# A change to a kernel

A Trainium2 kernel in raw Bass. Each change is traced through the code before it is run; then its result is given, and at the end why.

## The inputs

From the reference program:

~~~python
kernel_name = 'mk_sandwich_d2_jaxref_r8_92eb59'
~~~

The reference program's inputs, by name, type and shape:

~~~text
L0_attn_resid: float32 [4, 512, 128]
L0_attn_W_Q: float32 [32, 128, 32]
L0_attn_W_K: float32 [32, 128, 32]
L0_attn_W_V: float32 [256, 128, 1]
L0_attn_W_O: float32 [256, 1, 128]
L0_attn_b_Q: float32 [32, 32]
L0_attn_b_K: float32 [32, 32]
L0_attn_b_V: float32 [256, 1]
L0_attn_virtual_k: float32 [16, 32, 32]
L0_attn_virtual_v: float32 [16, 256, 1]
L0_ffn_wqkv: float32 [2, 128, 1536]
L0_ffn_q_scale: float32 [2, 64]
L0_ffn_k_scale: float32 [2, 64]
L0_ffn_wo: float32 [2, 512, 128]
L0_ffn_ln_g: float32 [2, 128]
L0_ffn_ln_b: float32 [2, 128]
L0_ffn_w1: float32 [2, 128, 682]
L0_ffn_b1: float32 [2, 682]
L0_ffn_w2: float32 [2, 341, 128]
L0_ffn_b2: float32 [2, 128]
L1_attn_gamma: float32 [128]
L1_attn_beta: float32 [128]
L1_attn_Wq: float32 [128, 128]
L1_attn_Wk: float32 [128, 128]
L1_attn_Wv: float32 [128, 128]
L1_attn_Wr: float32 [128, 128]
L1_attn_u_bias: float32 [16, 8]
L1_attn_v_bias: float32 [16, 8]
L1_attn_Wo: float32 [128, 128]
L1_attn_bo: float32 [128]
L1_attn_rel_pos_emb: float32 [1251, 128]
L1_ffn_w_gate: int32 [384, 128]
L1_ffn_w_up: int32 [384, 128]
L1_ffn_w_down: int32 [128, 384]
~~~

## The kernel

This version passes the check below. Parts that the changes do not touch are left out, as marked.

~~~python
from contextlib import ExitStack
import numpy as np
import concourse.bass as bass
from concourse import mybir
ALU = mybir.AluOpType
ACT = mybir.ActivationFunctionType
AX = mybir.AxisListType
F32 = mybir.dt.float32
F32R = mybir.dt.float32r
BF16 = mybir.dt.bfloat16
I32 = mybir.dt.int32
P = 128
B, N, D = 4, 512, 128
# ... lines 14 to 17 left out
AH, AD, AR, AV = 32, 32, 8, 16
GH = P // AD
AG = AH // GH
KN = N + AV
PITCH = N + AV
NB = 2
# ... lines 24 to 34 left out
class Store:
# ... lines 36 to 41 left out
    def sems(self, *names):
        return [self.sem(n) for n in names]
def clear(nc, sems):
    nums = sorted(s.num for s in sems)
    starts = [n for n in nums if n - 1 not in nums]
    ends = [n + 1 for n in nums if n + 1 not in nums]
    for first, end in zip(starts, ends):
        nc.all_engine_barrier(sems_to_clear=range(first, end))
def causal_attention(nc, X, zd, sd, ps, c, d):
    with ExitStack() as ctx:
# ... lines 52 to 60 left out
        with ExitStack() as ctx0:
# ... lines 62 to 66 left out
            st = s0.sb("st", [P, TT, 6])
            mv = s0.sb("mv", [P, TT, 2])
            rstd = s0.sb("rstd", [P, TT])
            names = (x_in, w_in, m_in, stats, stats_done, pow_done, xn_done, xt_done, xt_used, zeroed, vv_in, x0_done,
                     v_ready, v_done) = s0.sems(
                *"x_in w_in m_in stats stats_done pow_done xn_done xt_done xt_used zeroed vv_in x0_done v_ready v_done".split())
            with nc.Block() as block:
                @block.sync
# ... lines 75 to 84 left out
                @block.gpsimd
# ... lines 86 to 89 left out
                @block.vector
                def _(v):
                    v.wait_ge(x_in, 16)
                    for t in range(TT):
                        nc.vector.bn_stats(st[:, t, :], X[:, t, :]).then_inc(stats, 1)
                    v.wait_ge(stats, TT)
                    for t in range(TT):
                        nc.vector.bn_aggr(mv[:, t, :], st[:, t, :]).then_inc(stats, 1)
                    v.wait_ge(stats, 2 * TT)
                    nc.vector.tensor_scalar(mv[:, :, 1], mv[:, :, 1], EPS, None, ALU.add).then_inc(stats_done, 1)
                    v.wait_ge(pow_done, 1)
                    for t in range(TT):
                        if t >= 2:
                            v.wait_ge(xt_done, t - 1)
                        nc.vector.tensor_scalar(xn[:, t % 2, :], X[:, t, :], mv[:, t, 0:1], rstd[:, t:t + 1],
                                                ALU.subtract, ALU.mult).then_inc(xn_done, 1)
                    v.wait_ge(w_in, 32)
                    for n in range(TT + B):
                        v.wait_ge(v_ready, n + 1)
                        if n < TT:
                            r = P - AV if n % NT == NT - 1 else P
                            nc.vector.tensor_tensor(V[0:r, n // NT, n % NT, :], ps[0:r, 4 + n % 2, 0:AH * AR], bv[0:r],
                                                    ALU.add).then_inc(v_done, 1)
                        else:
                            for h in range(GH):
                                r = slice(32 * h, 32 * h + 32)
                                cols = slice(AR * h, AR * h + AR)
                                nc.vector.tensor_tensor(
                                    V0[r, n - TT], ps[r, 4 + n % 2, 0:AH * AR].rearrange("p (g c) -> p g c", g=AG)[:, :, cols],
                                    bv[r].rearrange("p (g c) -> p g c", g=AG)[:, :, cols], ALU.add).then_inc(v_done, 1)
                @block.tensor
                def _(pe):
                    for t in range(TT):
                        pe.wait_ge(xn_done, t + 1)
                        if t >= 4:
                            pe.wait_ge(xt_used, t - 3)
                        nc.tensor.transpose(ps[:, t % 4, 0:P], xn[:, t % 2, :], c["ident"][:]).then_inc(xt_done, 1)
                    pe.wait_ge(w_in, 32)
                    pe.wait_ge(xt_used, TT)
                    pe.wait_ge(x0_done, B)
                    for n in range(TT + B):
                        if n >= 2:
                            pe.wait_ge(v_done, n - 1 if n - 2 < TT else TT + GH * (n - 1 - TT))
                        if n < TT:
                            r = P - AV if n % NT == NT - 1 else P
                            nc.tensor.matmul(ps[0:r, 4 + n % 2, 0:AH * AR], xnT[:, P * n + AV:P * n + AV + r], wv[:],
                                             start=True, stop=True).then_inc(v_ready, 1)
                        else:
                            lhs = x0[:, n - TT].rearrange("p h k -> p (h k)")
                            nc.tensor.matmul(ps[:, 4 + n % 2, 0:AH * AR], lhs, wv[:],
                                             start=True, stop=True).then_inc(v_ready, 1)
                @block.scalar
                def _(act):
                    act.wait_ge(zeroed, 1)
                    for t in range(TT):
                        act.wait_ge(xt_done, t + 1)
                        if t % NT == 0:
                            first = ps[:, t % 4, 0:AV].rearrange("p (o k) -> p o k", o=1).to_broadcast([P, GH, AV])
                            nc.scalar.copy(x0[:, t // NT, :, 0:AV], first).then_inc(x0_done, 1)
                        nc.scalar.copy(xnT[:, P * t:P * t + P], ps[:, t % 4, 0:P]).then_inc(xt_used, 1)
            clear(nc, names)
        attention_groups(nc, s, zd, sd, ps, c, d, xnT, V, V0, own, W, bias, vk, mask)
def attention_groups(nc, s, zd, sd, ps, c, d, xnT, V, V0, own, W, bias, vk, mask):
    STEPS = AG * B // NB
    U = NB * GH
    UNITS = STEPS * U
    SLOTS = 2 * GH
    SW = 32
    SCALE = AD ** -0.5
    Qst = [s.sb(f"Qst{i}", [P, GH, NB, N], F32R) for i in range(2)]
    Kst = [s.sb(f"Kst{i}", [P, GH, NB, KN], F32R) for i in range(2)]
    qh = s.sb("qh", [P, NB, N], F32R)
    ql = s.sb("ql", [P, NB, N], F32R)
    kh = s.sb("kh", [P, NB, KN], F32R)
    kl = s.sb("kl", [P, NB, KN], F32R)
    rot = s.sb("rot", [P, 4, N])
    Pm = s.sb("Pm", [P, 2, NT, PITCH])
    PT = s.sb("PT", [P, SLOTS, 10, P])
    P0 = s.sb("P0", [P, 2, NT, GH * 32])
    P0T = s.sb("P0T", [P, N])
    Vm = s.sb("Vm", [P, 2, NT, GH * SW])
    V0m = s.sb("V0m", [P, 2, GH * SW])
    zs = s.sb("zs", [P, 2, N])
    tab = s.sb("tab", [P, 2, N])
    nm = s.sb("nm", [P, 2, NT])
    names = (w0, w1, pj_ready, stt_done, added, hi_done, lo_done, s_ready, nm_ready, exp_done, t_done, evd, eva, pv_done,
             tab_in, pad_done, ones_done, p0_done, p0_tr, p0_ev, vm_done, z_ready, z_ev, z0, z1, bounced) = s.sems(
        *("w0 w1 pj_ready stt_done added hi_done lo_done s_ready nm_ready exp_done t_done evd eva pv_done "
          "tab_in pad_done ones_done p0_done p0_tr p0_ev vm_done z_ready z_ev z0 z1 bounced").split())
    w_in, z_out = (w0, w1), (z0, z1)
    bounce = [[nc.dram_tensor(f"bounce{k}{m}", (2, P, KN), F32, kind="Internal").ap() for m in range(4)] for k in range(2)]
    stk = [s.sems(f"stk{k}0", f"stk{k}1") for k in range(2)]
    STK = 16 * 2 * 4
    PJ, O, SA, SC, TB = 0, 1, 2, 4, 5
    S_of = {3: 0, 2: 528, 1: 1024, 0: 1296}
    S = ps[:, SA:SC + 1, :].rearrange("p a n -> p (a n)")
    width = lambda qt: P * (qt + 1) + AV
    TBANK = [[(qt, 0) for qt in range(NT)], [(qt, 1) for qt in range(1, NT)], [(2, 2), (3, 2), (3, 3)]]
    KEYS = ((0, 4), (4, 7), (7, 9), (9, 10))
    PARTS = ((0, (1, 0)), (1, (3, 2)))
    buf = lambda st: st // 2 % 2
    filled = lambda st: STK * (st // 2 + 1)
    loaded = lambda st: 48 * (st // 4 + 1)
    with nc.Block() as block:
        @block.sync
        def _(sp):
            def weights(g):
                if g >= 2:
                    sp.wait_ge(stt_done, 8 * (2 * g - 2))
                    sp.wait_ge(lo_done, 4 * (2 * g - 2))
                k = g % 2
# ... lines 201 to 219 stand in the diff
                for h in range(GH):
                    r = GH * AR * g + AR * h
                    sp.dma_start(zd[b, r:r + AR, :], zs[SW * h:SW * h + AR, bb % 2, :]).then_inc(z_out[bb % 2], 16)
                    sp.dma_start(sd[b, GH * g + h:GH * g + h + 1, :], zs[SW * h + AR:SW * h + AR + 1, bb % 2, :])\
                        .then_inc(z_out[bb % 2], 16)
            weights(0)
# ... lines 226 to 238 stand in the diff
                store(bb)
            for k in range(2):
                sp.wait_ge(z_out[k], 16 * 2 * GH * STEPS)
        @block.gpsimd
        def _(pool):
            def add_pair(st, m):
                k = 4 * st + m
                pool.wait_ge(stt_done, 2 * k + 2)
                half = rot[:, 2 * (m % 2), :]
                nc.gpsimd.tensor_tensor(half, half, rot[:, 2 * (m % 2) + 1, :], ALU.add).then_inc(added, 1)
            def split_lo(st, m):
                k = 4 * st + m
                pool.wait_ge(hi_done, k + 1)
                hi, lo = ((qh, ql), (kh, kl))[m % 2]
                if k >= 4:
                    pool.wait_ge(bounced, 32 * (k - 3))
                ins = nc.gpsimd.tensor_tensor(lo[:, m // 2, 0:N], rot[:, 2 * (m % 2), :], hi[:, m // 2, 0:N].bitcast(F32),
                                              ALU.subtract)
                if m % 2:
                    ins = nc.gpsimd.tensor_tensor(kl[:, m // 2, N:KN], vk[:, buf(st), :], kh[:, m // 2, N:KN].bitcast(F32),
                                                  ALU.subtract)
                ins.then_inc(lo_done, 1)
            def first_keys(u):
                bb, h = u // GH, u % GH
                pool.wait_ge(exp_done, 4 * u + 4)
                if h == 0 and bb >= 2:
                    pool.wait_ge(p0_tr, bb - 1)
                nc.gpsimd.tensor_copy(P0[:, bb % 2, :, 32 * h:32 * h + AV], Pm[:, u % 2, :, 0:AV]).then_inc(p0_done, 1)
            for j, pad in enumerate((P0, Vm, V0m)):
                nc.gpsimd.memset(pad[:], 0.0).then_inc(pad_done, 1)
                pool.wait_ge(pad_done, j + 1)
            for m in range(4):
                add_pair(0, m)
                split_lo(0, m)
            for k in range(UNITS):
                st = k // U + 1
                if k % 2 == 1 and st < STEPS:
                    add_pair(st, k % U // 2)
                first_keys(k)
                if k % 2 == 1 and st < STEPS:
                    split_lo(st, k % U // 2)
        @block.tensor
        def _(pe):
            def project(st, n):
                k = 8 * st + n
                b = NB * (st % 2) + n // 4
                if k >= 1:
                    pe.wait_ge(stt_done, k)
                if st % 2 == 0 and n == 0:
                    pe.wait_ge(w_in[buf(st)], loaded(st))
                nc.tensor.matmul(ps[:, PJ, :], W[:, buf(st), n % 4, :], xnT[:, b * N:(b + 1) * N], start=True, stop=True)\
                    .then_inc(pj_ready, 1)
            def scores(u, part):
                st = u // U
                q, k = Qst[st % 2], Kst[st % 2]
                i, h = u % U // GH, u % GH
                if h == 0 and part == 0:
                    pe.wait_ge(stk[st % 2][i], filled(st))
                if u >= 1:
                    pe.wait_ge(nm_ready, 4 * (u - 1) + 2 + 2 * part)
                todo = (((1, ((0, 272),)), (0, ((0, 144),))), ((3, ((0, 512), (512, 16))), (2, ((0, 400),))))[part]
                for qt, pieces in todo:
                    for at, w in pieces:
                        lo = S_of[qt] + at
                        ins = nc.tensor.matmul(S[:, lo:lo + w], q[:, h, i, P * qt:P * qt + P], k[:, h, i, at:at + w],
                                               start=True, stop=True)
                ins.then_inc(s_ready, 1)
            def transposes(u, k):
                if k == 1:
# ... lines 308 to 326 stand in the diff
                    pe.wait_ge(vm_done, 2 * bb + 2)
                    pe.wait_ge(eva, 2 * GH * (bb + 1))
                    pe.wait_ge(evd, GH * (bb + 1))
                    if bb >= 1:
                        pe.wait_ge(z_ev, bb)
                for kt in kts:
                    a, z = KEYS[kt]
                    for h in range(GH):
                        ins = nc.tensor.matmul(ps[SW * h:SW * h + SW, O, P * kt:N], Vm[:, bb % 2, kt, SW * h:SW * h + SW],
                                               PT[:, (GH * bb + h) % SLOTS, a:z, :].rearrange("p j n -> p (j n)"),
                                               start=kt == 0, stop=False, skip_group_check=True)
                ins.then_inc(pv_done, 1)
            def first_values(bb):
                pe.wait_ge(p0_ev, bb + 1)
                nc.tensor.matmul(ps[:, O, :], V0m[:, bb % 2, :], P0T[:], start=False, stop=True, skip_group_check=True)\
                    .then_inc(z_ready, 1)
            for n in range(8):
                project(0, n)
            pe.wait_ge(ones_done, 4)
            for k in range(UNITS + 4):
                if k < UNITS:
                    scores(k, 0)
                if k >= 6 and k % GH == 2:
                    first_transposes((k - 6) // GH)
                if k < UNITS:
                    if k // U + 1 < STEPS:
                        project(k // U + 1, k % U)
                    scores(k, 1)
                if 1 <= k <= UNITS:
                    for part in (1, 2, 0):
                        transposes(k - 1, part)
                bb = (k - 5) // GH
                if k >= 5 and (k - 5) % GH < 3 and bb < UNITS // GH:
                    values(bb, ((0,), (1,), (2, 3))[(k - 5) % GH])
                    if (k - 5) % GH == 2:
                        first_values(bb)
        @block.vector
        def _(v):
            def rotate_half(st, n):
                k = 8 * st + n
                v.wait_ge(pj_ready, k + 1)
                if k >= 4:
                    v.wait_ge(lo_done, (k - 4) // 2 + 1)
                nc.vector.scalar_tensor_tensor(rot[:, n % 4, :], ps[:, PJ, :], bias[:, buf(st), n % 4:n % 4 + 1], tab[:, n % 2, :],
                                               ALU.add, ALU.mult).then_inc(stt_done, 1)
            def maxima(u, part):
                if part == 0 and u >= 2:
                    v.wait_ge(t_done, 3 * (u - 1))
                    v.wait_ge(p0_done, u - 1)
                v.wait_ge(s_ready, 2 * u + part + 1)
                for qt in PARTS[part][1]:
                    w = width(qt)
                    nc.vector.tensor_tensor_reduce(
                        out=Pm[:, u % 2, qt, 0:w], in0=S[:, S_of[qt]:S_of[qt] + w], in1=mask[:, N + AV - w:N + AV],
                        scale=-SCALE, scalar=-BIG, op0=ALU.add, op1=ALU.min, accum_out=nm[:, u % 2, qt:qt + 1]).then_inc(nm_ready, 1)
            def evacuate(u):
                v.wait_ge(t_done, 3 * u + 1)
                if u >= SLOTS:
                    v.wait_ge(pv_done, 3 * (u // GH - 2) + 2)
                nc.vector.tensor_copy(PT[:, u % SLOTS, 4:7, :].rearrange("p j n -> p (j n)"), ps[:, TB + 1, 0:3 * P])\
                    .then_inc(evd, 1)
            def first_evacuate(bb):
# ... lines 389 to 395 stand in the diff
                    v.wait_ge(z_ready, bb - 1)
                nc.vector.tensor_copy(
                    Vm[:, bb % 2].rearrange("p t (h x) -> p t h x", h=GH)[:, :, :, 0:AR],
                    V[:, b, :, g * GH * AR:(g + 1) * GH * AR].rearrange("p t (h r) -> p t h r", h=GH)).then_inc(vm_done, 1)
                nc.vector.tensor_tensor(V0m[:, bb % 2, :].rearrange("p (h x) -> p h x", h=GH)[:, :, 0:AR],
                                        V0[:, b, g, :].rearrange("p (o r) -> p o r", o=1).to_broadcast([P, GH, AR]),
                                        own[:].rearrange("p (h o) -> p h o", o=1).to_broadcast([P, GH, AR]),
                                        ALU.mult).then_inc(vm_done, 1)
            def outputs(bb):
                v.wait_ge(z_ready, bb + 1)
                if bb >= 2:
                    v.wait_ge(z_out[bb % 2], 16 * 2 * GH * (bb // 2))
                nc.vector.tensor_copy(zs[:, bb % 2, :], ps[:, O, :]).then_inc(z_ev, 1)
            v.wait_ge(tab_in, 16)
            v.wait_ge(w_in[0], 48)
            for n in range(8):
                rotate_half(0, n)
            v.wait_ge(pad_done, 3)
            for k in range(2):
                nc.vector.memset(Vm[:, k].rearrange("p t (h x) -> p t h x", h=GH)[:, :, :, AR:AR + 1], 1.0).then_inc(ones_done, 1)
                nc.vector.tensor_copy(V0m[:, k].rearrange("p (h x) -> p h x", h=GH)[:, :, AR], own[:]).then_inc(ones_done, 1)
            for k in range(UNITS + 5):
                if k < UNITS:
                    maxima(k, 0)
                if k >= 6 and k % GH == 2:
                    first_evacuate((k - 6) // GH)
                if k < UNITS:
                    if k // U + 1 < STEPS:
                        rotate_half(k // U + 1, k % U)
                    maxima(k, 1)
                    if k % GH == 2:
                        group_values(k // GH)
                if 1 <= k <= UNITS:
                    evacuate(k - 1)
                if k >= 8 and k % GH == 0:
                    outputs(k // GH - 2)
        @block.scalar
        def _(act):
            def split_hi(st, m):
                k = 4 * st + m
                act.wait_ge(added, k + 1)
                if k >= 4:
                    act.wait_ge(bounced, 32 * (k - 3))
                hi = (qh, kh)[m % 2]
                if m % 2:
                    if st % 2 == 0:
                        act.wait_ge(w_in[buf(st)], loaded(st))
                    nc.scalar.copy(kh[:, m // 2, N:KN], vk[:, buf(st), :])
                nc.scalar.copy(hi[:, m // 2, 0:N], rot[:, 2 * (m % 2), :]).then_inc(hi_done, 1)
            def exps(u):
                for part, tiles in PARTS:
                    act.wait_ge(nm_ready, 4 * u + 2 * part + 2)
                    for qt in tiles:
                        row = Pm[:, u % 2, qt, 0:width(qt)]
                        nc.scalar.activation(row, row, ACT.Exp, scale=-1.0, bias=nm[:, u % 2, qt:qt + 1]).then_inc(exp_done, 1)
            def evacuate(u):
                for order, (k, a, z) in enumerate(((2, 7, 10), (0, 0, 4))):
                    act.wait_ge(t_done, 3 * u + 2 + order)
                    if u >= SLOTS:
# ... lines 455 to 462 stand in the diff
                if k >= 1:
# ... lines 464 to 469 stand in the diff
    freq = np.concatenate([freq, freq])
    ang = (np.arange(N, dtype=np.float32)[:, None] / freq[None, :]).astype(np.float32)
    sign = np.where(np.arange(AD) < AD // 2, -1.0, 1.0)
    cos, sin = np.cos(ang).T, np.sin(ang).T * sign[:, None]
    t = np.stack([cos, sin], axis=1)
    return np.tile(t, (GH, 1, 1)).astype(np.float32)
def by_group(w):
    w = w.reshape(AG, GH, w.shape[1], w.shape[2]).transpose(0, 2, 1, 3)
    return w.reshape(AG, w.shape[1], -1)
def swap(w):
    return np.roll(w, w.shape[-1] // 2, axis=-1)
def arrays_of(i):
    a = {"x": i["L0_attn_resid"]}
    wq, wk, bq, bk = i["L0_attn_W_Q"], i["L0_attn_W_K"], i["L0_attn_b_Q"], i["L0_attn_b_K"]
    a["a_w"] = np.stack([by_group(w) for w in (wq, swap(wq), wk, swap(wk))], axis=2)
    a["a_b"] = np.stack([by_group(b[:, None, :])[:, 0] for b in (bq, swap(bq), bk, swap(bk))], axis=2)
    a["a_vk"] = by_group(i["L0_attn_virtual_k"].transpose(1, 0, 2)).reshape(AG, AV, P).transpose(0, 2, 1)
    a["a_vv"] = i["L0_attn_virtual_v"].reshape(AV, AH * AR)
    a["a_wv"] = i["L0_attn_W_V"].reshape(AH * AR, D).T
    a["a_bv"] = np.broadcast_to(i["L0_attn_b_V"].reshape(1, AH * AR), (P, AH * AR))
    a["a_wo"] = i["L0_attn_W_O"].reshape(2, P, D).transpose(1, 0, 2)
    a["a_sel"] = np.tile(np.repeat(np.eye(AH, dtype=np.float32), AR, axis=1).reshape(AH, 2, P), (B, 1, 1))
    a["a_tab"] = rope_tables()
    a["a_own"] = np.repeat(np.eye(GH, dtype=np.float32), AD, axis=0)
    a["ident"] = np.eye(P, dtype=np.float32)
    kk = np.arange(P)
    a["a_mask"] = np.concatenate([np.zeros((P, N + AV - P)), np.where(kk[None, :] > kk[:, None], BIG, 0.0)], axis=1).astype(np.float32)
    return a
class Norm:
    def __init__(self, s, name):
        self.st = s.sb(name + "_st", [P, NT, 6])
        self.mv = s.sb(name + "_mv", [P, NT, 2])
        self.rstd = s.sb(name + "_rstd", [P, NT])
        self.out = s.sb(name + "_out", [P, NT, D])
    def variance(self, nc, link, x, eps):
        for t in range(NT):
            link.add(nc.vector.bn_stats(self.st[:, t, :], x[:, t, :]))
        link.wait()
        for t in range(NT):
            link.add(nc.vector.bn_aggr(self.mv[:, t, :], self.st[:, t, :]))
        link.wait()
        return nc.vector.tensor_scalar(self.mv[:, :, 1], self.mv[:, :, 1], eps, None, ALU.add)
    def power(self, nc, c):
        return nc.gpsimd.tensor_tensor(self.rstd[:], self.mv[:, :, 1], c["mhalf"][:, 0:NT], ALU.pow)
    def apply(self, nc, link, out, x):
        for t in range(NT):
            link.add(nc.vector.tensor_scalar(out[:, t, :], x[:, t, :], self.mv[:, t, 0:1], self.rstd[:, t:t + 1],
                                             ALU.subtract, ALU.mult))
        link.wait()
FL, FH, FD = 2, 8, 64
FI = FH * FD
FW = 64
HID = int(D * 4 * 2 / 3)
HP = FH // 2
HC = 3
HW = HC * P
ONE = P - 32
FE = FD + 1
def local_layers(nc, X, zd, sd, ps, c, d, rw):
    with ExitStack() as ctx:
        s = Store(nc, ctx, "f")
        t = {
            "wqkv": s.sb("wqkv", [P, FL, 3 * FI]), "wo": s.sb("wo", [P, FL, 4, D]), "w1": s.sb("w1", [P, FL, 2, HW]),
            "w2": s.sb("w2", [P, FL, HC, D]), "b1": s.sb("b1", [P, FL, 2, HC]), "lgb": s.sb("lgb", [P, FL, 2]),
            "tab": s.sb("tab", [P, FL, 2, 2, NT, FD]), "band": s.sb("band", [P, 2, P]),
            "xb": s.sb("xb", [P, TT, D]), "hT": s.sb("hT", [P, B, N + 1]), "kT": s.sb("kT", [P, HP, B, FW + N]),
            "Vb": s.sb("Vb", [P, 4, FH, FE]), "Vs": s.sb("Vs", [P, 8, FH, FE]), "HT": s.sb("HT", [P, 2, HC, 2 * P]),
            "none": s.sb("none", [1, FW]),
        }
        with ExitStack() as ctx0:
            outputs_and_inputs(nc, Store(nc, ctx0, "o"), X, zd, sd, ps, c, d, t, rw)
        local_items(nc, s, X, ps, c, t)
def outputs_and_inputs(nc, s, X, zd, sd, ps, c, d, t, rw):
    wo = s.sb("wo", [P, 2, D])
    sel = s.sb("sel", [P, 2, P])
    z = s.sb("z", [P, B, 2, N])
    sums = s.sb("sums", [P, N])
    base = s.sb("base", [P, 2, 2, NT, FD])
    sc = s.sb("sc", [P, FL, 2, 2, FD])
    yn = s.sb("yn", [P, 2, NT, D])
    st = s.sb("st", [P, 2, B, NT, 6])
# ... lines 551 to 553 left out
    names = (s_in, w_in, sc_in, fw_in, rw_in, filled, tabbed, r_done, r_ready, z_done, y_ready, y_var, y_pow, y_shift, yn_done, x_done,
             f_var, f_pow, f_shift, xb_done, link_) = s.sems(
        *("s_in w_in sc_in fw_in rw_in filled tabbed r_done r_ready z_done y_ready y_var y_pow y_shift yn_done x_done "
          "f_var f_pow f_shift xb_done link").split())
    z_in = s.sems(*(f"z_in{b}" for b in range(B)))
    Y = 4
    with nc.Block() as block:
        @block.sync
        def _(sp):
# ... lines 563 to 568 left out
            for dst, src in ((base, "f_base"), (sc, "f_sc")):
                sp.dma_start(dst[:], d[src]).then_inc(sc_in, 16)
            for name in ("wqkv", "wo", "w1", "w2", "b1", "lgb", "band"):
                sp.dma_start(t[name][:], d["f_" + name]).then_inc(fw_in, 16)
            for dst, src in rw.tensors():
                sp.dma_start(dst[:], d["r_" + src]).then_inc(rw_in, 16)
            sp.wait_ge(fw_in, 7 * 16)
            sp.wait_ge(rw_in, 8 * 16)
        @block.tensor
# ... lines 578 to 602 left out
        @block.gpsimd
# ... lines 604 to 640 left out
        @block.scalar
# ... lines 642 to 660 left out
        @block.vector
# ... lines 662 to 720 left out
    clear(nc, [*names, *z_in])
# ... lines 722 to 726 left out
def local_items(nc, s, X, ps, c, tt):
# ... lines 728 to 742 left out
    on = s.sb("on", [P, 2, FI])
    oT = s.sb("oT", [P, 2, 4, P])
    hs = s.sb("hs", [P, 8, D])
    st = s.sb("st", [P, 4, 6])
# ... lines 747 to 755 left out
    names = (x_tr, hT_ev, qk_ready, v_ready, sq_done, v_ev, rope_done, add_done, sq_used, ss_done, rr_done, kmul_done,
             qkT_ready, qT_ev, kT_ev, s_ready, sm_done, exp_done, pt_ready, pt_ev, pv_done, on_done, oT_ready, oT_ev,
             y_ready, resid_done, var_done, pow_done, hn_done, hn_tr, hn_ev, up_ready, gelu_done, h_done, y2_ready, r2_done,
             fin_var, fin_pow, fin_done, link_) = s.sems(
        *("x_tr hT_ev qk_ready v_ready sq_done v_ev rope_done add_done sq_used ss_done rr_done kmul_done "
          "qkT_ready qT_ev kT_ev s_ready sm_done exp_done pt_ready pt_ev pv_done on_done oT_ready oT_ev "
          "y_ready resid_done var_done pow_done hn_done hn_tr hn_ev up_ready gelu_done h_done y2_ready r2_done "
          "fin_var fin_pow fin_done link").split())
    vs_in = s.sems("vs0", "vs1", "vs2", "vs3")
    hs_in = s.sems("hs0", "hs1", "hs2", "hs3")
# ... lines 766 to 777 left out
    with nc.Block() as block:
        @block.sync
# ... lines 780 to 805 left out
        @block.tensor
        def _(pe):
            def turn_x(i):
# ... lines 809 to 816 left out
                nc.tensor.transpose(ps[:, V, 0:P], xb[:, i.x, :], c["ident"][:]).then_inc(x_tr, 1)
            def project(i):
# ... lines 819 to 822 left out
                for j, bank in enumerate((Q, K, V)):
# ... lines 824 to 828 left out
            def turn_qk(i):
# ... lines 830 to 833 left out
                for j in range(2 * HP):
                    ins = nc.tensor.transpose(ps[:, S0 + j // HP, P * (j % HP):P * (j % HP) + P], R1[:, n % 2, P * j:P * j + P],
                                              c["ident"][:])
                ins.then_inc(qkT_ready, 1)
            def scores(i):
# ... lines 839 to 848 left out
                ins.then_inc(s_ready, 1)
            def turn_p(i, half):
# ... lines 851 to 856 left out
                for j in range(HP):
                    ins = nc.tensor.transpose(ps[:, T, P * j:P * j + P], Sm[:, n % 2, HP * half + j, :], c["ident"][:])
# ... lines 859 to 877 left out
            def turn_out(i):
                n = i.n
                pe.wait_ge(on_done, n + 1)
                for j in range(4):
                    ins = nc.tensor.transpose(ps[:, T, P * j:P * j + P], on[:, n % 2, P * j:P * j + P], c["ident"][:])
# ... lines 883 to 889 left out
            def turn_h(p, n):
                pe.wait_ge(hn_done, 2 * p + 2)
                pe.wait_ge(v_ev, min(n + 1, ITEMS))
                for j in range(2):
                    ins = nc.tensor.transpose(ps[:, V, P * j:P * j + P], hn[:, (2 * p + j) % 4, :], c["ident"][:])
# ... lines 895 to 952 left out
        @block.scalar
# ... lines 954 to 1033 left out
        @block.gpsimd
# ... lines 1035 to 1063 left out
        @block.vector
        def _(v):
# ... lines 1066 to 1096 left out
            def mask(i):
                n = i.n
                v.wait_ge(s_ready, n + 1)
# ... lines 1100 to 1194 left out
    clear(nc, [*names, *vs_in, *hs_in])
def xpos_tables():
# ... lines 1197 to 1207 left out
    a = np.stack([np.stack([cos * scale, cos / scale]), np.stack([sin * scale, sin / scale])])
    return a.reshape(2, 2, NT, P, FD).transpose(3, 0, 1, 2, 4).astype(np.float32)
def band_masks():
# ... lines 1211 to 1213 left out
    return np.stack([np.where(m, 0.0, -BIG) for m in (first, ok)], axis=1).astype(np.float32)
# ... lines 1215 to 1220 left out
def arrays_of_layers(i):
# ... lines 1222 to 1224 left out
    return {
# ... lines 1226 to 1230 left out
        "f_lgb": np.stack([i["L0_ffn_ln_g"], i["L0_ffn_ln_b"]], axis=-1).transpose(1, 0, 2),
        "f_sc": rows(np.stack([np.stack([qs, ks], 1), np.stack([swap(qs), swap(ks)], 1)], 1)),
# ... lines 1233 to 1260 left out
def relative_heads(nc, s, X, ps, c, d, rw, out):
    QUAD = RG * NT
    QUADS = B * RG
    STEPS = QUAD * QUADS
    PAIRS = STEPS // 2
# ... lines 1266 to 1303 left out
    names = (qv_done, qu_done, bd_ready, bd_ev, ac_ready, sx_done, exp_done, t_ready, t_ev, pv_done, rs_done, on_done, zeroed,
             vm_done, rs_tr, rs_ev, rs_ready, o_ev, y_ready, y_done, x_done, link_, var_, pow_,
             wgu_in, wd_in, w_done, gvar, gpow, gn_done, g_tr, gT_done, up_ready, g_done, h_done, hT_ready, hT_ev, gy_ready, ovar, opow,
     gx_done, stored,
     emb_ready, emb_ev, xvar, xpow, xn_done, x_tr, xT_done, q_ready, qu_ev, qv_ev, k_ready, k_ev, v_ready, v_ev) = s.sems(
        *("qv_done qu_done bd_ready bd_ev ac_ready sx_done exp_done t_ready t_ev pv_done rs_done on_done zeroed "
          "vm_done rs_tr rs_ev rs_ready o_ev y_ready y_done x_done link var pow "
          "wgu_in wd_in w_done gvar gpow gn_done g_tr gT_done up_ready g_done h_done hT_ready hT_ev gy_ready ovar opow "
          "gx_done stored "
          "emb_ready emb_ev xvar xpow xn_done x_tr xT_done q_ready qu_ev qv_ev k_ready k_ev v_ready v_ev").split())
    wr = s.sems(*(f"wr{k}" for k in range(BUFS)))
    rd = s.sems(*(f"rd{k}" for k in range(SCRATCH)))
    BDB, AC, TB, O = (0, 1, 7), 2, 4, 6
# ... lines 1317 to 1320 left out
    has = lambda n: 0 <= n < STEPS
# ... lines 1322 to 1327 left out
    with nc.Block() as block:
        @block.sync
# ... lines 1330 to 1356 left out
        @block.gpsimd
# ... lines 1358 to 1374 left out
        @block.tensor
        def _(pe):
# ... lines 1377 to 1380 left out
            def turn_x(b):
# ... lines 1382 to 1384 left out
                for t in range(NT):
                    ins = nc.tensor.transpose(ps[:, XB[b], P * t:P * t + P], xn[:, b, t, :], c["ident"][:])
# ... lines 1387 to 1426 left out
            def turn(n):
# ... lines 1428 to 1430 left out
                for j in range(NT):
                    ins = nc.tensor.transpose(ps[:, TB + n % 2, P * j:P * j + P], Sx[:, n // 2 % SCRATCH, n % 2, P * j:P * j + P],
                                              c["ident"][:])
                ins.then_inc(t_ready, 1)
            def values(quad, kt, half):
                b, r = quad // RG, quad % RG
                cols = slice(N // 2 * half, N // 2 * half + N // 2)
                if kt == 0 and half == 0:
                    pe.wait_ge(t_ev, QUAD * (quad + 1))
                    pe.wait_ge(vm_done, RG * (b + 1))
# ... lines 1441 to 1448 left out
            def finish(b, part):
                if part == 0:
                    pe.wait_ge(rs_done, b + 1)
                    pe.wait_ge(o_ev, b + 1)
                    for t in range(NT):
                        ins = nc.tensor.transpose(ps[0:RH, O, P * t:P * t + P], rs[:, t, :], c["ident"][:])
# ... lines 1455 to 1463 left out
            def turn_in(b):
# ... lines 1465 to 1467 left out
                for t in range(NT):
                    ins = nc.tensor.transpose(ps[:, XG[b], P * t:P * t + P], xn[:, b % (B - 1), t, :], c["ident"][:])
                ins.then_inc(g_tr, 1)
            def up(n):
                b, t = n // NT, n % NT
                if n == 0:
                    pe.wait_ge(w_done, 2)
                    pe.wait_ge(sx_done, STEPS)
# ... lines 1476 to 1484 left out
            def turn_h(n):
# ... lines 1486 to 1488 left out
                for k in range(GC):
                    ins = nc.tensor.transpose(ps[:, HTB, P * k:P * k + P], H[:, n % 2, P * k:P * k + P], c["ident"][:])
                ins.then_inc(hT_ready, 1)
            def down(n):
                b, t = n // NT, n % NT
                pe.wait_ge(hT_ev, n + 1)
                if n == 0:
                    pe.wait_ge(t_ev, STEPS)
# ... lines 1497 to 1511 left out
            for m in range(END):
# ... lines 1513 to 1526 left out
                if 0 <= quad < QUADS:
                    for piece, at_place in enumerate(spread(quad)):
# ... lines 1529 to 1544 left out
        @block.scalar
        def _(act):
# ... lines 1547 to 1560 left out
            def own_values(b, r):
# ... lines 1562 to 1567 left out
                nc.scalar.copy(Vm[:, b % 2, :, :, 40 * r:40 * r + RD],
                               V[:, b].rearrange("p t (g e) -> p t g e", g=RG)[:, :, :, RD * r:RD * r + RD]).then_inc(vm_done, 1)
# ... lines 1570 to 1630 left out
        @block.vector
        def _(v):
# ... lines 1633 to 1649 left out
            def mask(dst, src, quad, done, free, per):
# ... lines 1651 to 1655 left out
                nc.vector.tensor_scalar(dst[:, quad % 2, :], src[:, quad // RG, :], hm[:, quad % RG:quad % RG + 1], None,
# ... lines 1657 to 1666 left out
            def evacuate(n):
# ... lines 1668 to 1672 left out
                nc.vector.tensor_copy(PT[:, quad % 2, g, :, P * lt:P * lt + P],
                                      ps[:, TB + n % 2, :].rearrange("p (j n) -> p j n", j=NT)).then_inc(t_ev, 1)
# ... lines 1675 to 1779 left out
    clear(nc, [*names, *wr, *rd])
def arrays_of_rest(i):
    emb = i["L1_attn_rel_pos_emb"][MAX_LEN - (N - 1):MAX_LEN - (N - 1) + RW]
    p = np.arange(P)
    return {
        "r_w": np.stack([i["L1_attn_Wq"], i["L1_attn_Wk"], i["L1_attn_Wv"], i["L1_attn_Wr"]], axis=1),
        "r_gb": np.stack([i["L1_attn_gamma"], i["L1_attn_beta"]], axis=1),
        "r_uv": np.stack([i["L1_attn_u_bias"].reshape(P), i["L1_attn_v_bias"].reshape(P)], axis=1),
# ... lines 1788 to 1792 left out
        "g_wgu": np.stack([i["L1_ffn_w_gate"].T, i["L1_ffn_w_up"].T], axis=1),
        "g_wd": i["L1_ffn_w_down"].T.reshape(GC, P, D).transpose(1, 0, 2),
    }
def program(nc, d, out):
    with ExitStack() as ctx:
        s = Store(nc, ctx, "m")
        X = s.sb("X", [P, TT, D])
        c = {"ident": s.sb("ident", [P, P]), "mhalf": s.sb("mhalf", [P, 16])}
        ps = ctx.enter_context(nc.psum_tensor("ps", [P, 8, 512], F32))
        names = c_in, c_done = s.sems("c_in", "c_done")
        with nc.Block() as block:
            @block.sync
            def _(sp):
                sp.dma_start(c["ident"][:], d["ident"]).then_inc(c_in, 16)
                sp.wait_ge(c_in, 16)
            @block.vector
# ... lines 1809 to 1811 left out
        clear(nc, names)
# ... lines 1813 to 1830 left out
~~~

## The check

Each version is built for the chip and then run in the instruction-level simulator with its race detector on. The run must end, and the outputs must be finite and agree with the reference within bounds. A version can fail by a data race, a semaphore race, a deadlock, NaN or inf, wrong values, a read of memory that it has not written, or a refusal by the build. The simulator fills memory that was never written with NaN and refuses most reads of bytes that still belong to an earlier tile.

## Change 1, to the kernel above

~~~diff
--- before.py
+++ after.py
@@ -201,19 +201,13 @@
                 sp.dma_start(W[:, k], d["a_w"][g]).then_inc(w_in[k], 16)
                 sp.dma_start(bias[:, k], d["a_b"][g]).then_inc(w_in[k], 16)
                 sp.dma_start(vk[:, k], d["a_vk"][g]).then_inc(w_in[k], 16)
-            def stack(st, m):
+            def to_memory(st, m):
                 i, k = m // 2, 4 * st + m
                 width_ = (N, KN)[m % 2]
-                dst, halves = ((Qst, (qh, ql)), (Kst, (kh, kl)))[m % 2]
+                halves = ((qh, ql), (kh, kl))[m % 2]
                 for j, (src, made) in enumerate(zip(halves, (hi_done, lo_done))):
                     sp.wait_ge(made, k + 1)
                     sp.dma_start(bounce[st % 2][m][j, :, 0:width_], src[:, i].bitcast(F32)).then_inc(bounced, 16)
-                sp.wait_ge(bounced, 32 * (k + 1))
-                if st >= 2:
-                    sp.wait_ge(s_ready, 2 * (U * (st - 2) + GH * (i + 1)))
-                for block, j in enumerate(((0, 1, 0, 1), (0, 0, 1, 1))[m % 2]):
-                    sp.dma_start(dst[st % 2][32 * block:32 * block + 32, :, i].bitcast(F32),
-                                 bounce[st % 2][m][j, :, 0:width_].rearrange("(h c) n -> c h n", h=GH)).then_inc(stk[st % 2][i], 16)
             def store(bb):
                 g, b = bb // B, bb % B
                 sp.wait_ge(z_ev, bb + 1)
@@ -226,13 +220,13 @@
             sp.dma_start(tab[:], d["a_tab"]).then_inc(tab_in, 16)
             weights(1)
             for m in range(4):
-                stack(0, m)
+                to_memory(0, m)
             for st in range(STEPS):
                 if st % 2 == 1 and st // 2 + 2 < AG:
                     weights(st // 2 + 2)
                 for m in range(4):
                     if st + 1 < STEPS:
-                        stack(st + 1, m)
+                        to_memory(st + 1, m)
                     if m % 2 == 0 and 2 * st + m // 2 >= 2:
                         store(2 * st + m // 2 - 2)
             for bb in range(2 * STEPS - 2, 2 * STEPS):
@@ -308,19 +302,19 @@
                     pe.wait_ge(exp_done, 4 * u + 4)
                     if u >= 1:
                         pe.wait_ge(evd, u)
+                    if u >= GH and u % GH == 1:
+                        pe.wait_ge(p0_ev, u // GH)
                 elif u >= 1:
                     pe.wait_ge(eva, 2 * u - (1 if k == 2 else 0))
-                if k == 0 and u >= GH and u % GH == 1:
-                    pe.wait_ge(p0_ev, u // GH)
                 for j, (qt, kt) in enumerate(TBANK[k]):
                     at = AV + P * kt
                     ins = nc.tensor.transpose(ps[:, TB + k, P * j:P * j + P], Pm[:, u % 2, qt, at:at + P], c["ident"][:])
                 ins.then_inc(t_done, 1)
             def first_transposes(bb):
                 pe.wait_ge(p0_done, GH * (bb + 1))
-                pe.wait_ge(eva, 2 * min(GH * (bb + 1) + 1, UNITS))
+                pe.wait_ge(evd, min(GH * (bb + 1) + 1, UNITS))
                 for qt in range(NT):
-                    ins = nc.tensor.transpose(ps[:, TB, P * qt:P * qt + P], P0[:, bb % 2, qt, :], c["ident"][:])
+                    ins = nc.tensor.transpose(ps[:, TB + 1, P * qt:P * qt + P], P0[:, bb % 2, qt, :], c["ident"][:])
                 ins.then_inc(p0_tr, 1)
             def values(bb, kts):
                 if kts[0] == 0:
@@ -389,7 +383,7 @@
                 v.wait_ge(p0_tr, bb + 1)
                 if bb >= 1:
                     v.wait_ge(z_ready, bb)
-                nc.vector.tensor_copy(P0T[:], ps[:, TB, :]).then_inc(p0_ev, 1)
+                nc.vector.tensor_copy(P0T[:], ps[:, TB + 1, :]).then_inc(p0_ev, 1)
             def group_values(bb):
                 g, b = bb // B, bb % B
                 if bb >= 2:
@@ -455,8 +449,20 @@
                         act.wait_ge(pv_done, 3 * (u // GH - 2) + 3)
                     nc.scalar.copy(PT[:, u % SLOTS, a:z, :].rearrange("p j n -> p (j n)"), ps[:, TB + k, 0:P * (z - a)])\
                         .then_inc(eva, 1)
+            def stack(st, m):
+                i, k = m // 2, 4 * st + m
+                width_ = (N, KN)[m % 2]
+                dst = (Qst, Kst)[m % 2]
+                act.wait_ge(bounced, 32 * (k + 1))
+                if st >= 2:
+                    act.wait_ge(s_ready, 2 * (U * (st - 2) + GH * (i + 1)))
+                for block, j in enumerate(((0, 1, 0, 1), (0, 0, 1, 1))[m % 2]):
+                    act.dma_start(dst[st % 2][32 * block:32 * block + 32, :, i].bitcast(F32),
+                                  bounce[st % 2][m][j, :, 0:width_].rearrange("(h c) n -> c h n", h=GH)).then_inc(stk[st % 2][i], 16)
             for m in range(4):
                 split_hi(0, m)
+            for m in range(4):
+                stack(0, m)
             for k in range(UNITS + 1):
                 if k < UNITS:
                     exps(k)
@@ -464,6 +470,8 @@
                     evacuate(k - 1)
                 if k % 2 == 1 and k < UNITS and k // U + 1 < STEPS:
                     split_hi(k // U + 1, k % U // 2)
+                if k % 2 == 0 and k >= 4 and (k - 4) // U + 1 < STEPS:
+                    stack((k - 4) // U + 1, (k - 4) % U // 2)
     clear(nc, [*names, *stk[0], *stk[1]])
 def rope_tables():
     freq = (np.float32(10000.0) ** (np.arange(AD // 2, dtype=np.float32) / np.float32(AD / 2))).astype(np.float32)
~~~

### Trace

1. The diff, in order.
 - `stack` on sync becomes `to_memory`. It keeps the two DRAM writes per k that increment `bounced`, and loses `wait_ge(bounced, 32 * (k + 1))`, the `s_ready` wait and the four reads into Qst/Kst.
 - The sync calls are renamed.
 - `transposes`: the `p0_ev` wait moves from part 0 to part 1.
 - `first_transposes`: waits on `evd` instead of `eva`, and writes bank TB+1 instead of TB.
 - `first_evacuate` reads TB+1.
 - Scalar gains `stack`: waits on `bounced` and `s_ready`, then four DMAs into Qst/Kst incrementing `stk`.
 - Scalar calls it four times after the first `split_hi` calls, then at even k from 4.

2. Constants: GH = 128/32 = 4, AG = 8, STEPS = 8*4/2 = 16, U = 8, UNITS = 128. Banks: PJ 0, O 1, S 2 to 4, TB 5, TB+1 6, TB+2 7.

3. Does bank 6 carry two tenants at once? At PE k=6, `first_transposes(0)` waits `evd` >= min(5, 128) = 5. Iterations 1 to 5 have issued transposes(0..4, 1), and evd 5 means all five were copied out. It writes 512 columns, exactly one bank. The next bank-6 writer is transposes(5, 1): 5 >= 4 and 5 % 4 == 1, so it waits `p0_ev` >= 1, which comes from `nc.vector.tensor_copy(P0T[:], ps[:, TB + 1, :])`. At k=66, bb=15: evd >= 65 covers u=64, and transposes(65, 1) waits p0_ev >= 16. At k=126, bb=30: evd >= 125, then u=125 waits p0_ev 31. At k=130, bb=31: evd >= 128, and no transposes follow. Closed, and the vector reader of both tenants is one in-order engine.

4. Is a dependency lost on bank 5? P0 no longer touches it. Parts 2 and 0 keep `wait_ge(eva, 2 * u - (1 if k == 2 else 0))`, and `values` has its own `eva` and `evd` waits. P0T's write still waits `z_ready` >= bb. Nothing is lost.

5. Can the earlier `p0_ev` wait deadlock? PE at k=6 waits in transposes(5, 1) for first_evacuate(0). Vector reaches that after maxima(6, 0), which needs t_done 15 (transposes up to u=4), p0_done 5 and s_ready 13 (scores(6, 0), issued earlier in this PE iteration). Evacuate(4) ran in vector iteration 5, so evd 5 is reachable. No cycle.

6. Are the moved DMAs legal and placed in time? A plain copy from the Activation queue is HWDGE with no cast, since both sides are viewed as F32. Step 1 is needed by PE at scores(8, 0), which waits `stk[1][0]` >= 128. Scalar issues stack(1, 0) at k=4 and stack(1, 1) at k=6, eight DMAs of 16. Scalar at k=6 does exps(6) and evacuate(5), both fed by PE iteration 6. For i=1, k=8 and 10 precede u=12. Last: st=15, m=3 at k=122, within range(129). The `s_ready` wait for st=2, i=0 is 8, long met. No deadlock.

7. Is bounce memory overwritten too soon? to_memory(st+2, m) reuses bounce[st%2][m]. Its hi_done/lo_done come after projection of st+2, which PE issues after scores on st waited `stk` full for both i; project(st+2, ·) starts at u = 8(st+1), after u = 8st+4. The reads are finished by then. Closed.

8. What does a wait on `bounced` now prove? The removed sync line forced k's two DMAs to total 32(k+1) before k+1's DMA could be issued. Now sync runs to_memory(0, 0..3) held only by hi_done and lo_done. Those come from scalar and gpsimd: `if k >= 4: ... wait_ge(bounced, ...)` does not apply to k = 0..3, and scalar runs all four `split_hi(0, m)` before `stack(0, 0)`. So nothing orders the DMAs of k = 1, 2, 3 after completion of those of k = 0; up to eight DMAs may be in flight on one semaphore.

9. First trip: `act.wait_ge(bounced, 32)` in stack(0, 0). Let k=0's hi DMA contribute 16, its lo DMA 12, and k=1's hi DMA 4. The value is 32 while four engines' share of bounce[0][0][1] has not landed. The Trainium skill's page on DMA (Bandwidth & Descriptors) states that each of up to 16 engines posts its own increment, that completion is not FIFO per issuing engine, and that two DMAs in flight sharing a semaphore can satisfy the earlier one's wait early. The same sync queue therefore does not close this.

10. Does something else separate them? Gpsimd does add_pair(0, 1) after split_lo(0, 0), and scalar's split_hi(0, 1) waits for `added` 2; these delay k=1's hi DMA behind k=0's lo computation. They are elapsed time only: neither waits for k=0's lo DMA to finish. The order is unproved.

11. Middle trip: st=1. split_hi for m=1 runs at scalar k=3, before stack(1, 0) at k=4, which waits bounced 32*5 = 160. to_memory(1, 1), k index 5, may thus already have incremented toward 192. The reuse guards are loosened likewise: split_hi and split_lo at index 4 wait `bounced` >= 32 before overwriting qh and ql[:, 0], while indices 1 to 3 can supply part of the 32. The 128 wait of stack(0, 3) needs every issued increment, since index 4 cannot be produced before it on scalar.

12. Is the full total drained before `clear`? Scalar's final wait is 32*64 = 2048, all the increments, and PE waits for the last `stk` fills. The end is clean.

13. Weighing: the bank 6 move closes through `evd` and `p0_ev`, and liveness holds. The open fault is `bounced`: from the first wait of 32, increments of different unordered DMAs can meet it. It exists by structure and is met in the prologue; a resulting stale bounce read is a secondary consequence. The forecast is a semaphore race reported on `bounced`.

Verdict before the run: it fails with a semaphore race (chance of passing: 9 in 100).

### Result

The version failed with a semaphore race.

~~~text
SemaphoreRace: Activation (I-7596) waits for semaphore $141 a_bounced >= 32, which can be met by SP (I-389) (incremented it to 16), SP (I-391) (incremented it to 32) and also by SP (I-397) (incremented it to 80), SP (I-399) (incremented it to 96): on hardware the wait may pass after either.
~~~

## Trying a fix

Steps 8 and 9 found it. The wait for 32 is `stack(0, 0)`; I-389 and I-391 are k=0's writes, and totals 80 and 96 make I-397 and I-399 k=2's. The repair must order each pair after the previous pair's landing, on sync, which also covers step 11's guards.

~~~diff
--- before.py
+++ after.py
@@ -209,4 +209,5 @@
                     sp.wait_ge(made, k + 1)
                     sp.dma_start(bounce[st % 2][m][j, :, 0:width_], src[:, i].bitcast(F32)).then_inc(bounced, 16)
+                sp.wait_ge(bounced, 32 * (k + 1))
             def store(bb):
                 g, b = bb // B, bb % B
~~~

Pair k+1 is issued only after sync has seen 32 * (k + 1), so its increments follow those that every wait on `bounced` counts, on scalar and gpsimd alike. The wait depends only on DMAs already issued, so it adds no cycle. The reads into Qst and Kst stay on scalar. The remaining risk is a hidden fault in the bank 6 move or in the reuse of `bounce`, both of which trace closed. Chance of passing: 88 in 100.

The patched version passed the check.

The run confirms that pairs issued each after the previous pair has landed leave no race on `bounced`; the patched version was not run on a chip. The patch cures the fault, giving up the overlap of bounce pairs and holding `store` behind each landing. A wait for `32 * k` at the head of `to_memory`, for k >= 1, would give the same order without holding the `store` between two pairs (not run). "The repair must order each pair" is too strict: a semaphore for each slot, with guarded reuse, would be another repair. "also covers step 11's guards" needs a limit: at index 4 they were already covered by the 128 wait.

## Why change 1 failed

The rule is in the message and in the Trainium skill's DMA page: DMAs in flight on one semaphore can fill each other's count. Among DMAs in flight on one semaphore, an increment that a wait did not count is safe only when it is ordered after the wait or after the increments that the wait counted. Before the change, sync's own wait gave both: sync issued pair k+1 after that wait, and so after the increments that the wait counted. A chip could be harmed, since `stack(0, 0)` might read unfinished bounce data (not run).

The trace in hindsight. Right cause. Step 8 decided it with the removed wait, and step 9 gave the arithmetic: 16 + 12 + 4 = 32. Step 11 is false where it says that the guards at index 4 are loosened and that "indices 1 to 3 can supply part of the 32". Scalar runs `stack(0, 3)`, waiting for 128 = 4 * 32, before `split_hi(1, 0)`, and `split_lo(1, 0)` waits for `hi_done` 5, so index 0 has landed by then. The step's own last sentence says as much.

Later guards were open: `split_hi(2, 0)`, index 8, waits for 160 after `stack(1, 2)` has waited for 224, which is short of the 256 that indices 0 to 7 can supply.

The result bears out step 10's point that elapsed time gives no order, though the message lists increments that fit k=2 and not k=1's, of which steps 9 and 10 speak. The patched version keeps the bank 6 move and the scalar-queue reads, which supports steps 3 to 7 and 12 in the simulator only.

To carry over. When a change moves a DMA completion wait off the issuing queue to a consumer, check whether the removed wait also kept later DMAs from adding to the same semaphore. If so, something must still order the later DMAs after the consumer's wait or after the increments that it counts, as a wait on the issuing queue does, or the consumer's wait must need every increment that can have been issued, as the 128 wait of `stack(0, 3)` does, or each slot that can be in flight needs its own semaphore, with reuse guarded by its full total.
